# A change to a kernel

A Trainium2 kernel in Tile for eight cores. Each change is traced through the code before it is run; then its result is given, and at the end why.

## The inputs

From the reference program:

~~~python
kernel_name = 'mk_xattn_ffn_d1_seqx_r4_d366f7'
~~~

The reference program's inputs, by name, type and shape, before any split over the cores:

~~~text
x: bfloat16 [2, 1024, 256]
ctx_1024: bfloat16 [2, 77, 256]
L0_xattn_ln_m_g: bfloat16 [256]
L0_xattn_ln_m_b: bfloat16 [256]
L0_xattn_ln_l_g: bfloat16 [256]
L0_xattn_ln_l_b: bfloat16 [256]
L0_xattn_Wq: bfloat16 [256, 1024]
L0_xattn_Wkv: bfloat16 [256, 2048]
L0_xattn_Wout: bfloat16 [1024, 256]
L0_ffn_group_centroids: bfloat16 [8, 256]
L0_ffn_expert_centroids: bfloat16 [32, 256]
L0_ffn_bias: bfloat16 [32]
L0_ffn_wg: bfloat16 [32, 256, 512]
L0_ffn_wu: bfloat16 [32, 256, 512]
L0_ffn_wd: bfloat16 [32, 512, 256]
L0_ffn_sg: bfloat16 [256, 512]
L0_ffn_su: bfloat16 [256, 512]
L0_ffn_sd: bfloat16 [512, 256]
~~~

## The kernel

This version passes the check below.

~~~python
from concourse import mybir
import concourse.bass as bass
BF = mybir.dt.bfloat16
F16 = mybir.dt.float16
F32 = mybir.dt.float32
I32 = mybir.dt.int32
U32 = mybir.dt.uint32
ALU = mybir.AluOpType
ACT = mybir.ActivationFunctionType
AX = mybir.AxisListType
RG = [list(range(8))]
EPS = 1e-5
ALL = ("core_a", "core_b", "hbm")
NK = 1101
CAP = 320
def input_shard_spec():
    return {
        "x": (None, ALL, None),
        "L0_xattn_Wq": (None, ALL),
        "L0_ffn_wg": (ALL, None, None),
        "L0_ffn_wu": (ALL, None, None),
        "L0_ffn_wd": (ALL, None, None),
    }
def kernel(tc, ins, outs):
    nc = tc.nc
    out = outs[0]
    x = ins["x"]
    ctx = ins["ctx_1024"]
    PSUM = bass.MemoryType.PSUM
    with (
        tc.sbuf_pool(name="cst", bufs=1) as cst,
        tc.sbuf_pool(name="big", bufs=1) as big,
        tc.sbuf_pool(name="wk", bufs=3) as wk,
        tc.sbuf_pool(name="sm", bufs=4) as sm,
        tc.tile_pool(name="dr", bufs=1, space=bass.MemoryType.DRAM) as dr,
        tc.tile_pool(name="psS", bufs=2, space=PSUM) as psS,
        tc.tile_pool(name="psO", bufs=1, space=PSUM) as psO,
        tc.tile_pool(name="psM", bufs=2, space=PSUM) as psM,
    ):
        xs = big.tile([128, 2, 256], BF, name="xs")
        for b in range(2):
            (nc.sync, nc.scalar)[b].dma_start(out=xs[:, b, :], in_=x[b])
        pid = nc.sync.partition_id()
        xc = [big.tile([77, 256], BF, name=f"xc{b}") for b in range(2)]
        wq = big.tile([128, 2, 128], BF, name="wq")
        wk_ = big.tile([128, 2, 128], BF, name="wk_")
        wv = big.tile([128, 2, 128], BF, name="wv")
        wkv = ins["L0_xattn_Wkv"]
        gbb = cst.tile([128, 4, 2], BF, name="gbb")
        GB = ["ln_l_g", "ln_l_b", "ln_m_g", "ln_m_b"]
        for i in range(2):
            nc.scalar.dma_start(out=gbb[:, i, :], in_=ins["L0_xattn_" + GB[i]].rearrange("(c p) -> p c", p=128))
        nc.sync.dma_start(out=wk_[:], in_=wkv[:, bass.ds(pid * 128, 128)].rearrange("(c p) f -> p c f", p=128))
        nc.scalar.dma_start(out=wq[:], in_=ins["L0_xattn_Wq"].rearrange("(c p) f -> p c f", p=128))
        nc.sync.dma_start(out=wv[:], in_=wkv[:, bass.ds(pid * 128 + 1024, 128)].rearrange("(c p) f -> p c f", p=128))
        for b in range(2):
            nc.sync.dma_start(out=xc[b][:], in_=ctx[b])
        for i in range(2, 4):
            nc.sync.dma_start(out=gbb[:, i, :], in_=ins["L0_xattn_" + GB[i]].rearrange("(c p) -> p c", p=128))
        cen = cst.tile([40, 256], BF, name="cen")
        nc.sync.dma_start(out=cen[0:8, :], in_=ins["L0_ffn_group_centroids"][:, :])
        nc.sync.dma_start(out=cen[8:40, :], in_=ins["L0_ffn_expert_centroids"][:, :])
        biasb = cst.tile([128, 32], BF, name="biasb")
        nc.sync.dma_start(out=biasb[:], in_=ins["L0_ffn_bias"][:].unsqueeze(0).to_broadcast([128, 32]))
        wo = big.tile([128, 8, 256], BF, name="wo")
        sg = big.tile([128, 2, 512], BF, name="sg")
        su = big.tile([128, 2, 512], BF, name="su")
        sd = big.tile([128, 4, 256], BF, name="sd")
        wg = big.tile([128, 4, 2, 512], BF, name="wg")
        wu = big.tile([128, 4, 2, 512], BF, name="wu")
        wd = big.tile([128, 4, 4, 256], BF, name="wd")
        def bulk():
            loads = []
            loads.append(nc.sync.dma_start(out=wo[:], in_=ins["L0_xattn_Wout"].rearrange("(c p) f -> p c f", p=128)))
            loads.append(nc.sync.dma_start(out=sg[:], in_=ins["L0_ffn_sg"].rearrange("(c p) f -> p c f", p=128)))
            loads.append(nc.sync.dma_start(out=su[:], in_=ins["L0_ffn_su"].rearrange("(c p) f -> p c f", p=128)))
            loads.append(nc.sync.dma_start(out=sd[:], in_=ins["L0_ffn_sd"].rearrange("(c p) f -> p c f", p=128)))
            for e in range(4):
                loads.append(nc.sync.dma_start(out=wg[:, e], in_=ins["L0_ffn_wg"][e].rearrange("(c p) f -> p c f", p=128)))
                loads.append(nc.sync.dma_start(out=wu[:, e], in_=ins["L0_ffn_wu"][e].rearrange("(c p) f -> p c f", p=128)))
                loads.append(nc.sync.dma_start(out=wd[:, e], in_=ins["L0_ffn_wd"][e].rearrange("(c p) f -> p c f", p=128)))
            for d in loads:
                tc.add_manual_dep(d.ins, lead_end.ins.name, mybir.DependencyInfo(mybir.DependencyClass.Sync, mybir.DependencyReason.DATA), reason="behind the token exchange")
        warm = cst.tile([128, 512], BF, name="warm")
        nc.vector.memset(warm[:], 1.0)
        ones_b = warm[:, 0:128]
        onesf = cst.tile([128, 128], F32, name="onesf")
        nc.gpsimd.memset(onesf[:], 1.0)
        nhalf = cst.tile([128, 16], F32, name="nhalf")
        nc.vector.memset(nhalf[:], -0.5)
        idb = cst.tile([128, 128], BF, name="idb")
        nc.gpsimd.affine_select(out=idb[:], in_=ones_b, compare_op=ALU.is_equal, fill=0.0, base=0, pattern=[[-1, 128]], channel_multiplier=1)
        idf = cst.tile([128, 128], F32, name="idf")
        nc.gpsimd.affine_select(out=idf[:], in_=onesf[:], compare_op=ALU.is_equal, fill=0.0, base=0, pattern=[[-1, 128]], channel_multiplier=1)
        ut = cst.tile([128, 128], BF, name="ut")
        nc.gpsimd.affine_select(out=ut[:], in_=ones_b, compare_op=ALU.is_gt, fill=0.0, base=0, pattern=[[1, 128]], channel_multiplier=-1)
        actw = cst.tile([128, 1], F32, name="actw")
        nc.scalar.activation(out=actw[:], in_=nhalf[:, 0:1], func=ACT.Exp)
        tokf = cst.tile([128, 16], F32, name="tokf")
        iop = cst.tile([128, 320, 8], F16, name="iop")
        trash = cst.tile([128, 3], F32, name="trash")
        msk = cst.tile([128, 4, 8], F32, name="msk")
        val = [cst.tile([128, 4, 8, 3], F32, name=f"val{b}") for b in range(2)]
        part = dr.tile([2048 + 384, 256], BF, name="part")
        zt = big.tile([128, 2048], BF, name="zt")
        def iota_slots():
            nc.gpsimd.iota(iop[:], [[1, 320], [0, 8]], base=0, channel_multiplier=0, allow_small_or_imprecise_dtypes=True)
        def moe_consts():
            nc.gpsimd.iota(tokf[:], [[128, 16]], base=0, channel_multiplier=1, allow_small_or_imprecise_dtypes=True)
            nc.gpsimd.iota(trash[:], [[128, 3]], base=2048, channel_multiplier=1, allow_small_or_imprecise_dtypes=True)
            nc.gpsimd.memset(msk[:], 1.0)
            nc.gpsimd.memset(msk[:, :, 0:1], 0.0)
            for b in range(2):
                nc.gpsimd.memset(val[b][:], 1.0)
                for e in range(4):
                    nc.gpsimd.tensor_copy(val[b][:, e, :, 0], tokf[:, b * 8:b * 8 + 8])
        def zeros():
            nc.gpsimd.memset(zt[:], 0.0)
            for i in range(2):
                nc.sync.dma_start(out=part[i * 1024:(i + 1) * 1024, :].rearrange("(p a) f -> p (a f)", p=128), in_=zt[:])
            nc.sync.dma_start(out=part[2048:2432, :].rearrange("(p a) f -> p (a f)", p=128), in_=zt[:, 0:768])
        lt = [big.tile([128, 2, 128], BF, name=f"lt{b}") for b in range(2)]
        latT = [big.tile([128, 8, 2, 128], BF, name=f"latT{b}") for b in range(2)]
        oA = [big.tile([128, 8, 128], BF, name=f"oA{b}") for b in range(2)]
        xS = [big.tile([128, 8, 256], BF, name=f"xS{b}") for b in range(2)]
        gl = [big.tile([128, 8, 4], F32, name=f"gl{b}") for b in range(2)]
        gs = [big.tile([128, 8, 4], BF, name=f"gs{b}") for b in range(2)]
        ev = [big.tile([128, 8, 256], BF, name=f"ev{b}") for b in range(2)]
        fa = [big.tile([128, 8, 256], BF, name=f"fa{b}") for b in range(2)]
        landing = [t[:] for ts in (latT, oA, xS, gl, gs, ev, fa) for t in ts]
        meet = tc.collective(replica_groups=RG, shared_outs=landing, sems=len(landing))
        cc = meet.__enter__()
        slots_left = list(cc.sems)
        def xchg(dst, src, **kw):
            sem = slots_left.pop(0)
            inc = cc.remote_dma_broadcast_einops(dst, src, remote_sem=sem, **kw)
            cc.wait_inc(sem, inc, acquire=[dst])
        latC = [big.tile([128, 2, 77], BF, name=f"latC{b}") for b in range(2)]
        qTa = big.tile([128, 2048], BF, name="qTa")
        kTa = big.tile([128, 2 * NK], BF, name="kTa")
        vsa = big.tile([128, 2, 9, 2, 65], BF, name="vsa")
        qT = [qTa[:, b * 1024:b * 1024 + 1024] for b in range(2)]
        kT = [kTa[:, b * NK:b * NK + NK] for b in range(2)]
        vs = [vsa[:, b] for b in range(2)]
        for b in range(2):
            nc.gpsimd.memset(vs[b][:, :, :, 64:65], 1.0)
        gb = cst.tile([128, 4, 2], F32, name="gb")
        nc.vector.tensor_copy(gb[:, 0:2], gbb[:, 0:2])
        class Norm:
            def __init__(self, xsrc, nt, np_, c1, c0, tag):
                self.a = (xsrc, np_, c1, c0)
                self.st = sm.tile([128, 4, 6], F32, name="st" + tag)
                self.mv = sm.tile([128, 4, 2], F32, name="mv" + tag)
                self.vv = sm.tile([128, 4], F32, name="vv" + tag)
                self.rs = sm.tile([128, 4], F32, name="rs" + tag)
            def stat(self, *ts):
                xsrc, n, c1, c0 = self.a
                for t in ts:
                    nc.vector.bn_stats(out=self.st[:n, t], in_=xsrc(t))
            def rstd(self, t0, t1):
                xsrc, n, c1, c0 = self.a
                for t in range(t0, t1):
                    nc.vector.bn_aggr(out=self.mv[:n, t], in_=self.st[:n, t])
                nc.vector.tensor_scalar(out=self.vv[:n, t0:t1], in0=self.mv[:n, t0:t1, 1], scalar1=c1, scalar2=c0, op0=ALU.mult, op1=ALU.add)
                nc.gpsimd.tensor_tensor(out=self.rs[:n, t0:t1], in0=self.vv[:n, t0:t1], in1=nhalf[:n, t0:t1], op=ALU.pow)
            def zed(self, t):
                xsrc, n, c1, c0 = self.a
                z = wk.tile([128, 256], BF, name="z", bufs=6)
                nc.vector.tensor_scalar(out=z[:n], in0=xsrc(t), scalar1=self.mv[:n, t, 0:1], scalar2=self.rs[:n, t:t + 1], op0=ALU.subtract, op1=ALU.mult)
                return z
        def flip(pt, z, np_=128):
            for h in range(2):
                nc.tensor.transpose(pt[:, h, 0:np_], z[:np_, h * 128:(h + 1) * 128], idb[:np_, :np_])
        def aff(eng, dst, src, i0, h):
            if eng is nc.scalar:
                nc.scalar.activation(out=dst, in_=src, func=ACT.Identity, scale=gb[:, i0, h:h + 1], bias=gb[:, i0 + 1, h:h + 1])
            else:
                nc.vector.tensor_scalar(out=dst, in0=src, scalar1=gb[:, i0, h:h + 1], scalar2=gb[:, i0 + 1, h:h + 1], op0=ALU.mult, op1=ALU.add)
        def bank(tag):
            if tag == "pm":
                return psM.tile([128, 512], F32, name="pm", tag="pm")
            return psO.tile([128, 512], F32, name="pj", tag=tag)
        def qk_mm(b, w, g, tag="pm"):
            pp = bank(tag)
            for h in range(2):
                nc.tensor.matmul(pp[:], lhsT=w[:, h, :], rhs=latT[b][:, 4 * g:4 * g + 4, h, :], start=(h == 0), stop=(h == 1))
            return pp
        def q_cp(eng, b, g, pp):
            (nc.scalar.copy if eng is nc.scalar else nc.vector.tensor_copy)(out=qT[b][:, 512 * g:512 * g + 512], in_=pp[:])
        def k_cp(b, g, pp):
            return nc.vector.tensor_copy(kT[b][:, 512 * g:512 * g + 512], pp[:])
        def v_mm(b, g, tag="pm"):
            pv = bank(tag)
            for t in range(4):
                for h in range(2):
                    nc.tensor.matmul(pv[:, t * 128:(t + 1) * 128], lhsT=latT[b][:, g * 4 + t, h, :], rhs=wv[:, h, :], start=(h == 0), stop=(h == 1))
            return pv
        def v_cp(b, g, pv):
            nc.vector.tensor_copy(vs[b][:, g * 4:g * 4 + 4, :, 0:64], pv[:].rearrange("p (t h d) -> p t h d", t=4, h=2))
        def c_lat(b, z):
            pt = psM.tile([128, 2, 512], BF, name="pm", tag="pm")
            flip(pt, z, 77)
            for h in range(2):
                aff(nc.vector, latC[b][:, h, :], pt[:, h, 0:77], 2, h)
        def c_kv(b):
            pp = psM.tile([128, 512], F32, name="pm", tag="pm")
            for h in range(2):
                nc.tensor.matmul(pp[:, 256:333], lhsT=wk_[:, h, :], rhs=latC[b][:, h, :], start=(h == 0), stop=(h == 1))
            for h in range(2):
                nc.tensor.matmul(pp[:77, 0:128], lhsT=latC[b][:, h, :], rhs=wv[:, h, :], start=(h == 0), stop=(h == 1))
            nc.vector.tensor_copy(kT[b][:, 1024:NK], pp[:, 256:333])
            nc.vector.tensor_copy(vs[b][:77, 8, :, 0:64], pp[:77, 0:128].rearrange("p (h d) -> p h d", h=2))
        def warm_pe(n, pool=None):
            if pool is psS:
                fill = psS.tile([128, 2, 512], F32, name="ps")[:, 0, :]
            else:
                fill = psO.tile([128, 512], F32, name="fill", tag="po1")[:]
            for i in range(n):
                nc.tensor.matmul(fill, lhsT=warm[:, 0:128], rhs=warm[:], start=True, stop=True)
        nrm = [Norm(lambda t, b=b: xs[:, b, :], 1, 128, 1.0 + EPS, EPS * EPS, f"x{b}") for b in range(2)]
        nrc = Norm(lambda t: xc[t][:], 2, 77, 1.0, EPS, "c")
        def lead():
            for b in range(2):
                nrm[b].stat(0)
                nrm[b].rstd(0, 1)
            for b in range(2):
                z = nrm[b].zed(0)
                for h in range(2):
                    pt = psM.tile([128, 128], BF, name="pt", tag="pm") if h == 0 else psO.tile([128, 128], BF, name="pt", tag="po0")
                    nc.tensor.transpose(pt[:], z[:, h * 128:(h + 1) * 128], idb[:])
                    aff((nc.vector, nc.scalar)[h], lt[b][:, h, :], pt[:], 0, h)
                nrc.stat(b)
                warm_pe((2, 5)[b])
                xchg(latT[b][:], lt[b][:], repeat="R p h f -> S p R h f")
            nrc.rstd(0, 2)
            nc.vector.tensor_copy(gb[:, 2:4], gbb[:, 2:4])
            nc.gpsimd.memset(alt[:, 512:2048], 0.0)
            pq = qk_mm(0, wq, 0)
            pk = qk_mm(0, wk_, 0)
            pk1 = qk_mm(0, wk_, 1, "po0")
            q_cp(nc.scalar, 0, 0, pq)
            nc.vector.tensor_copy(kT[0][:, 0:128], pk[:, 0:128])
            nc.vector.tensor_copy(kT[0][:, 128:512], pk[:, 128:512])
            return k_cp(0, 1, pk1)
        def v_(b, g, tag="pm"):
            v_cp(b, g, v_mm(b, g, tag))
        def q_(b, g):
            q_cp(nc.vector, b, g, qk_mm(b, wq, g))
        def k_(b, g):
            k_cp(b, g, qk_mm(b, wk_, g))
        hb = cst.tile([128, 2], BF, name="hb")
        nc.gpsimd.memset(hb[:], 0.0)
        nc.gpsimd.memset(hb[0:64, 0:1], 1.0)
        nc.gpsimd.memset(hb[64:128, 1:2], 1.0)
        mx = cst.tile([128, 7], F32, name="mx")
        nc.gpsimd.memset(mx[:], 0.0)
        keep = cst.tile([128, 1], F32, name="keep")
        nc.gpsimd.memset(keep[:], 1.0)
        kid = cst.tile([128, 128], BF, name="kid")
        alt = big.tile([128, 2048], BF, name="alt")
        scr = big.tile([128, 2 * (NK + 1024)], BF, name="scr")
        flag = cst.tile([1, 1], I32, name="flag")
        SAFE = (8.0 * 60.0) ** 2
        def square(b, n, lo, hi, eng=nc.gpsimd):
            t = (kT, qT)[n][b]
            o = b * (NK + 1024) + n * NK
            eng.tensor_tensor(out=scr[:, o + lo:o + hi], in0=t[:, lo:hi], in1=t[:, lo:hi], op=ALU.mult)
        def norms(b, parts):
            pn = psM.tile([128, 17, 2], F32, name="pm", tag="pm")
            j = 0
            todo = []
            for n, t0, t1, col in parts:
                o = b * (NK + 1024) + n * NK
                rows = 77 if t0 == 8 else 128
                for t in range(t0, t1):
                    nc.tensor.matmul(pn[:rows, j + t - t0, :], lhsT=scr[:, o + t * 128:o + t * 128 + rows], rhs=hb[:], start=True, stop=True)
                todo.append((rows, j, j + t1 - t0, col))
                j += t1 - t0
            for rows, j0, j1, col in todo:
                nc.vector.tensor_reduce(out=mx[:rows, col:col + 1], in_=pn[:rows, j0:j1, :], axis=AX.XY, op=ALU.max)
        m1 = sm.tile([1, 7], F32, name="m1")
        m2 = sm.tile([1, 2], F32, name="m2")
        def verdict(part):
            if part == 0:
                nc.gpsimd.tensor_reduce(out=m1[:], in_=mx[:], axis=AX.C, op=ALU.max)
                return
            nc.vector.tensor_reduce(out=m2[:, 0:1], in_=m1[:, 0:4], axis=AX.X, op=ALU.max)
            nc.vector.tensor_reduce(out=m2[:, 1:2], in_=m1[:, 4:7], axis=AX.X, op=ALU.max)
            nc.vector.tensor_scalar(out=flag[:], in0=m2[:, 0:1], scalar1=m2[:, 1:2], scalar2=SAFE, op0=ALU.mult, op1=ALU.is_ge)
        def with_max():
            kc, qc = scr[:, 0:NK], scr[:, NK:NK + 512]
            wide = scr[:, NK + 513:NK + 513 + 2048].bitcast(F32)
            ex, mb = wide[:, 0:512], wide[:, 512:1024]
            vf = big.tile([128, 2, 9, 128], BF, name="vf")
            row = big.tile([1, 512], F32, name="row")
            rhl = big.tile([1, 2, 512], BF, name="rhl")
            oc = big.tile([128, 512], BF, name="oc")
            nc.vector.memset(vf[:], 1.0)
            v_(1, 1)
            def logits(h, c):
                nk = 128 if c < 8 else 77
                pf = psM.tile([128, 512], F32, name="pm", tag="pm")
                nc.tensor.matmul(pf[:nk], lhsT=kc[64 * h:64 * h + 64, c * 128:c * 128 + nk], rhs=qc[64 * h:64 * h + 64, :], start=True, stop=True)
                return nk, pf
            with tc.For_i(0, 4) as i:
                b = i // 2
                nc.vector.tensor_copy(kc, kTa[:, bass.ds(b * NK, NK)])
                nc.vector.tensor_copy(qc, qTa[:, bass.ds(i * 512, 512)])
                for h in range(2):
                    nc.vector.tensor_copy(vf[:, h, 0:8, 0:64].unsqueeze(1), vsa[:, bass.ds(b, 1), 0:8, h, 0:64])
                    nc.vector.tensor_copy(vf[:77, h, 8:9, 0:64].unsqueeze(1), vsa[:77, bass.ds(b, 1), 8:9, h, 0:64])
                for h in range(2):
                    for c in range(9):
                        nk, pf = logits(h, c)
                        if c == 0:
                            nc.vector.tensor_copy(ex, pf[:])
                        else:
                            nc.vector.tensor_tensor(out=ex[:nk], in0=pf[:nk], in1=ex[:nk], op=ALU.max)
                    nc.gpsimd.tensor_reduce(out=row[:], in_=ex, axis=AX.C, op=ALU.max)
                    nc.vector.tensor_copy(rhl[:, 0, :], row[:])
                    nc.vector.tensor_tensor(out=rhl[:, 1, :], in0=row[:], in1=rhl[:, 0, :], op=ALU.subtract)
                    pf = psM.tile([128, 512], F32, name="pm", tag="pm")
                    for j in range(2):
                        nc.tensor.matmul(pf[:], lhsT=ones_b[0:1, :], rhs=rhl[:, j, :], start=(j == 0), stop=(j == 1))
                    nc.vector.tensor_copy(mb, pf[:])
                    po = psO.tile([128, 512], F32, name="po", tag=f"po{h}")
                    for c in range(9):
                        nk, pf = logits(h, c)
                        nc.vector.tensor_tensor(out=ex[:nk], in0=pf[:nk], in1=mb[:nk], op=ALU.subtract)
                        pw = wk.tile([128, 512], BF, name="pw", bufs=1)
                        nc.scalar.activation(out=pw[:nk], in_=ex[:nk], func=ACT.Exp, scale=0.125)
                        nc.tensor.matmul(po[:], lhsT=vf[:nk, h, c, :], rhs=pw[:nk], start=(c == 0), stop=(c == 8))
                    nc.vector.reciprocal(out=mb[0:64], in_=po[64:128])
                    nc.vector.tensor_tensor(out=oc[64 * h:64 * h + 64], in0=po[0:64], in1=mb[0:64], op=ALU.mult)
                nc.vector.tensor_copy(alt[:, bass.ds(i * 512, 512)], oc[:])
            nc.vector.tensor_copy(oT[0][:, 0:512], alt[:, 0:512])
            nc.vector.memset(keep[:], 0.0)
            nc.vector.memset(ons[1][:], 0.0)
            nc.vector.memset(qT[1], 0.0)
            nc.vector.memset(pss[20][:], 0.0)
            for i in (18, 19):
                nc.vector.memset(pes[i][:], 1.0)
        oT = [big.tile([128, 1024], BF, name=f"oT{b}") for b in range(2)]
        pes = {}
        pos = {}
        ons = {}
        pss = {}
        def score(i):
            blk, c = divmod(i, 9)
            b, qb = divmod(blk, 2)
            nk = 128 if c < 8 else 77
            ps = psS.tile([128, 2, 512], F32, name="ps")
            for h in range(2):
                nc.tensor.matmul(ps[:nk, h, :], lhsT=kT[b][64 * h:64 * h + 64, c * 128:c * 128 + nk], rhs=qT[b][64 * h:64 * h + 64, qb * 512:(qb + 1) * 512], start=True, stop=True)
            pss[i] = ps
        def expo(i):
            nk = 128 if i % 9 < 8 else 77
            pe = wk.tile([128, 2, 512], BF, name="pe", bufs=5)
            nc.scalar.activation(out=pe[:nk], in_=pss[i][:nk], func=ACT.Exp, scale=0.125)
            pes[i] = pe
        last = {}
        def half(i, u):
            blk, c = divmod(i, 9)
            po, pe = pos[blk], pes[i]
            if last and last[0][0] != u and (c, u) != (0, 0):
                turn_ = nc.tensor.nop()
                for h in range(2):
                    tc.add_manual_dep(turn_.ins, last[h][1].ins.name, mybir.DependencyInfo(mybir.DependencyClass.Sync, mybir.DependencyReason.DATA), reason="one row tile at a time in a bank")
            for q in range(4):
                for h in range(2):
                    k0 = 64 * (h ^ u)
                    m = nc.tensor.matmul(po[h][:, q, :], lhsT=pe[k0:k0 + 64, h, q * 128:(q + 1) * 128], rhs=vs[blk // 2][k0:k0 + 64, c, h, :], start=(c == 0 and q == 0 and u == 0), stop=False, skip_group_check=True)
                    if q == 3:
                        last[h] = (u, m)
        def mix(i):
            blk, c = divmod(i, 9)
            b, qb = divmod(blk, 2)
            if c == 0:
                pos[blk] = [psO.tile([128, 4, 65], F32, name=f"po{h}") for h in range(2)]
            else:
                half(i - 1, c % 2)
                pes.pop(i - 1)
            if c < 8:
                half(i, c % 2)
                return
            po = pos[blk]
            pe = pes.pop(i)
            for h in range(2):
                for q in range(4):
                    nc.tensor.matmul(po[h][:, q, :], lhsT=pe[:77, h, q * 128:(q + 1) * 128], rhs=vs[b][:77, c, h, :], start=False, stop=True, skip_group_check=True)
            on = wk.tile([128, 4, 2, 64], BF, name="on")
            rc = sm.tile([128, 2, 4, 1], F32, name="rc")
            for h in range(2):
                nc.vector.reciprocal(out=rc[:, h], in_=po[h][:, :, 64:65])
            w = 2 if blk == 3 else 4
            for q in range(0, 4, w):
                for h in range(2):
                    nc.vector.tensor_tensor(out=on[:, q:q + w, h, :], in0=po[h][:, q:q + w, 0:64], in1=rc[:, h, q:q + w].to_broadcast([128, w, 64]), op=ALU.mult)
            ons[blk] = on
        def close(blk):
            b, qb = divmod(blk, 2)
            on = ons[blk]
            if blk == 3:
                for u in range(2):
                    pt = psM.tile([128, 256], F32, name="pm", tag="pm")
                    nc.tensor.matmul(pt[:], lhsT=idb[:], rhs=alt[:, 1536 + u * 256:1792 + u * 256], start=True, stop=False, skip_group_check=True)
                    for q in range(2):
                        nc.tensor.matmul(pt[:, q * 128:(q + 1) * 128], lhsT=on[:, 2 * u + q].rearrange("p h d -> p (h d)"), rhs=kid[:], start=False, stop=True, skip_group_check=True)
                    (nc.vector.tensor_copy, nc.scalar.copy)[u](out=oT[1][:, 512 + u * 256:768 + u * 256], in_=pt[:])
                return
            pt = psM.tile([128, 512], BF, name="pm", tag="pm")
            for q in range(4):
                nc.tensor.transpose(pt[:, q * 128:(q + 1) * 128], on[:, q].rearrange("p h d -> p (h d)"), idb[:])
            dst = oT[b][:, qb * 512:(qb + 1) * 512]
            if blk == 0:
                nc.vector.tensor_copy(dst, pt[:])
            else:
                nc.vector.scalar_tensor_tensor(out=dst, in0=pt[:], scalar=keep[:], in1=alt[:, blk * 512:blk * 512 + 512], op0=ALU.mult, op1=ALU.add)
        x1 = [big.tile([128, 256], F32, name=f"x1{b}") for b in range(2)]
        xfT = big.tile([128, 2, 256], BF, name="xfT")
        cT = cst.tile([128, 2, 40], F32, name="cT")
        xall = dr.tile([2048, 256], BF, name="xall")
        def centroids():
            cf = sm.tile([40, 256], F32, name="cf", bufs=1)
            cs = sm.tile([40, 1], F32, name="cs")
            cm = sm.tile([40, 1], F32, name="cm")
            cq = sm.tile([40, 256], F32, name="cq", bufs=1)
            nc.vector.tensor_copy(cf[:], cen[:])
            nc.vector.scalar_tensor_tensor(out=cq[:], in0=cf[:], scalar=1.0, in1=cf[:], op0=ALU.mult, op1=ALU.mult, accum_out=cs[:])
            nc.vector.tensor_reduce(out=cm[:], in_=cf[:], axis=AX.X, op=ALU.add)
            nc.vector.tensor_scalar(out=cs[:], in0=cs[:], scalar1=1e-24, scalar2=None, op0=ALU.max)
            nc.vector.tensor_scalar(out=cm[:], in0=cm[:], scalar1=1.0 / 256, scalar2=None, op0=ALU.mult)
            rc = sm.tile([40, 1], F32, name="crc")
            nc.gpsimd.tensor_tensor(out=rc[:], in0=cs[:], in1=nhalf[:40, 0:1], op=ALU.pow)
            yield
            nc.vector.tensor_scalar(out=cf[:], in0=cf[:], scalar1=cm[:], scalar2=rc[:], op0=ALU.subtract, op1=ALU.mult)
            yield
            pc = psM.tile([128, 2, 40], F32, name="pm", tag="pm")
            for h in range(2):
                nc.tensor.transpose(pc[:, h, :], cf[:, h * 128:(h + 1) * 128], idf[:40, :40])
            nc.vector.tensor_copy(cT[:], pc[:])
            yield
        def post(b):
            xchg(oA[b][:], oT[b][:], rearrange="R p (S f) -> S p R f")
            yield
            px = psM.tile([128, 256], F32, name="pm", tag="pm")
            for r in range(8):
                nc.tensor.matmul(px[:], lhsT=oA[b][:, r, :], rhs=wo[:, r, :], start=(r == 0), stop=(r == 7))
                if r == 3:
                    yield
            nc.vector.tensor_tensor(out=x1[b][:], in0=px[:], in1=xs[:, b, :], op=ALU.add)
            yield
            st = sm.tile([128, 6], F32, name="st1")
            mv = sm.tile([128, 2], F32, name="mv1")
            nc.vector.bn_stats(out=st[:], in_=x1[b][:])
            pt = psM.tile([128, 2, 128], F32, name="pm", tag="pm")
            for h in range(2):
                nc.tensor.transpose(pt[:, h, :], x1[b][:, h * 128:(h + 1) * 128], idf[:])
            nc.vector.bn_aggr(out=mv[:], in_=st[:])
            av = sm.tile([128, 3], F32, name="av")
            rn = sm.tile([128, 2], F32, name="rn")
            xT32 = sm.tile([128, 2, 128], F32, name="xT32", bufs=1)
            nc.vector.tensor_scalar(out=av[:, 2:3], in0=mv[:, 1:2], scalar1=1e-24, scalar2=1e-24 * EPS, op0=ALU.mult, op1=ALU.add)
            nc.vector.scalar_tensor_tensor(out=av[:, 1:2], in0=mv[:, 1:2], scalar=256.0, in1=av[:, 2:3], op0=ALU.mult, op1=ALU.max)
            nc.gpsimd.tensor_tensor(out=rn[:, 1:2], in0=av[:, 1:2], in1=nhalf[:, 0:1], op=ALU.pow)
            if b == 0:
                nc.vector.tensor_copy(xT32[:], pt[:])
            else:
                nc.scalar.copy(out=xT32[:], in_=pt[:])
            nc.vector.tensor_scalar(out=av[:, 0:1], in0=mv[:, 1:2], scalar1=EPS, scalar2=None, op0=ALU.add)
            nc.gpsimd.tensor_tensor(out=rn[:, 0:1], in0=av[:, 0:1], in1=nhalf[:, 0:1], op=ALU.pow)
            yield
            psc = psM.tile([128, 40], F32, name="pm", tag="pm")
            for h in range(2):
                nc.tensor.matmul(psc[:], lhsT=xT32[:, h, :], rhs=cT[:, h, :], start=(h == 0), stop=(h == 1))
            g8 = sm.tile([128, 8], F32, name="g8")
            nc.vector.max(out=g8[:], in_=psc[:, 0:8])
            pn = sm.tile([128, 8, 1], F32, name="pn")
            nc.vector.tensor_scalar(out=pn[:, :, 0], in0=psc[:, 0:8], scalar1=g8[:, 3:4], scalar2=-1e9, op0=ALU.is_lt, op1=ALU.mult)
            es = sm.tile([128, 8, 4], F32, name="es", bufs=2)
            ef = es[:].rearrange("p g e -> p (g e)")
            nc.vector.scalar_tensor_tensor(out=ef, in0=psc[:, 8:40], scalar=rn[:, 1:2], in1=biasb[:], op0=ALU.mult, op1=ALU.add)
            nc.vector.tensor_tensor(out=es[:], in0=es[:], in1=pn[:].to_broadcast([128, 8, 4]), op=ALU.add)
            m8 = sm.tile([128, 8], F32, name="m8")
            nc.vector.max(out=m8[:], in_=ef)
            sl32 = sm.tile([128, 32], BF, name="sl32", bufs=2)
            nc.vector.tensor_scalar(out=sl32[:], in0=ef, scalar1=m8[:, 3:4], scalar2=None, op0=ALU.is_ge)
            xchg(gs[b][:], sl32[:], rearrange="R p (S f) -> S p R f")
            yield
            dd = sm.tile([128, 32], F32, name="dd", bufs=2)
            nc.vector.tensor_scalar(out=dd[:], in0=ef, scalar1=m8[:, 0:1], scalar2=-69.0, op0=ALU.subtract, op1=ALU.max)
            xb = sm.tile([128, 256], BF, name="xb", bufs=2)
            nc.vector.tensor_scalar(out=xb[:], in0=x1[b][:], scalar1=mv[:, 0:1], scalar2=rn[:, 0:1], op0=ALU.subtract, op1=ALU.mult)
            xchg(xS[b][:], xb[:], repeat="R p f -> S p R f")
            nc.sync.dma_start(out=xall[b * 1024:(b + 1) * 1024, :].rearrange("(c p) f -> p c f", p=128), in_=xS[b][:])
            yield
            ptb = psM.tile([128, 2, 128], BF, name="pm", tag="pm")
            for h in range(2):
                nc.tensor.transpose(ptb[:, h, :], xb[:, h * 128:(h + 1) * 128], idb[:])
            yield
            ee = sm.tile([128, 32], F32, name="ee", bufs=2)
            nc.scalar.activation(out=ee[:], in_=dd[:], func=ACT.Exp)
            nc.vector.tensor_copy(xfT[:, :, b * 128:(b + 1) * 128], ptb[:])
            ssum = sm.tile([128, 1], F32, name="ssum")
            gu = sm.tile([128, 32], F32, name="gu", bufs=2)
            nc.vector.scalar_tensor_tensor(out=gu[:], in0=ef, scalar=m8[:, 3:4], in1=ee[:], op0=ALU.is_ge, op1=ALU.mult, accum_out=ssum[:])
            gt = sm.tile([128, 32], F32, name="gt", bufs=2)
            nc.vector.reciprocal(out=ssum[:], in_=ssum[:])
            nc.vector.tensor_scalar(out=gt[:], in0=gu[:], scalar1=ssum[:], scalar2=None, op0=ALU.mult)
            xchg(gl[b][:], gt[:], rearrange="R p (S f) -> S p R f")
            yield
        sel = [big.tile([128, 4, 8], BF, name=f"sel{b}") for b in range(2)]
        tot = big.tile([128, 4, 1], BF, name="tot")
        pos16 = [big.tile([128, 4, 8], F16, name=f"pos16{b}") for b in range(2)]
        lof = [big.tile([128, 4, 8], F16, name=f"lof{b}") for b in range(2)]
        hif = [big.tile([128, 4, 8, 1], F32, name=f"hif{b}") for b in range(2)]
        def slots(b):
            inc = big.tile([128, 4, 8], F32, name=f"inc{b}")
            exc = big.tile([128, 4, 8], BF, name=f"exc{b}")
            pen = big.tile([128, 4, 8], F32, name=f"pen{b}")
            posi = big.tile([128, 4, 8], I32, name=f"posi{b}")
            loi = big.tile([128, 4, 8], I32, name=f"loi{b}")
            hii = big.tile([128, 4, 8], I32, name=f"hii{b}")
            nc.vector.tensor_scalar(out=sel[b][:], in0=gs[b][:].rearrange("p r e -> p e r"), scalar1=0.5, scalar2=None, op0=ALU.is_gt)
            nc.vector.tensor_tensor_scan(out=inc[:].rearrange("p e c -> p (e c)"), data0=msk[:].rearrange("p e c -> p (e c)"), data1=sel[b][:].rearrange("p e c -> p (e c)"), initial=0.0, op0=ALU.mult, op1=ALU.add)
            nc.vector.tensor_tensor(out=exc[:], in0=inc[:], in1=sel[b][:], op=ALU.subtract)
            if b == 0:
                nc.vector.tensor_copy(tot[:], inc[:, :, 7:8])
            nc.vector.tensor_scalar(out=pen[:], in0=sel[b][:], scalar1=-4096.0, scalar2=4096.0, op0=ALU.mult, op1=ALU.add)
            yield
            pp = psM.tile([128, 4, 8], F32, name="pm", tag="pm")
            nc.tensor.matmul(pp[:], lhsT=ut[:], rhs=sel[b][:], start=True, stop=False)
            if b == 1:
                nc.tensor.matmul(pp[:], lhsT=ones_b, rhs=tot[:].to_broadcast([128, 4, 8]), start=False, stop=False)
            nc.tensor.matmul(pp[:], lhsT=ones_b, rhs=exc[:], start=False, stop=True)
            nc.vector.tensor_tensor(out=pos16[b][:], in0=pp[:], in1=pen[:], op=ALU.add)
            nc.vector.tensor_tensor(out=posi[:], in0=pp[:], in1=pen[:], op=ALU.add)
            yield
            nc.vector.tensor_scalar(out=loi[:], in0=posi[:], scalar1=127, scalar2=None, op0=ALU.bitwise_and)
            nc.vector.tensor_scalar(out=hii[:], in0=posi[:], scalar1=7, scalar2=None, op0=ALU.logical_shift_right)
            nc.vector.tensor_copy(lof[b][:], loi[:])
            nc.vector.tensor_copy(hif[b][:, :, :, 0], hii[:])
            nc.vector.tensor_copy(val[b][:, :, :, 1], gl[b][:].rearrange("p r e -> p e r"))
            yield
        def onehot(b, c0, c1):
            oh = wk.tile([128, 320, c1 - c0], F16, name="oh", tag=f"oh{c1 - c0}", bufs=2)
            nc.vector.tensor_tensor(out=oh[:], in0=iop[:, :, 0:c1 - c0], in1=pos16[b][:, 0, c0:c1].unsqueeze(1).to_broadcast([128, 320, c1 - c0]), op=ALU.is_equal)
            return oh
        def pick(xg0, oh, b, c0, c1):
            for h in range(2):
                for c in range(c0, c1):
                    nc.tensor.matmul(xg0[h][:], lhsT=xS[b][:, c, h * 128:(h + 1) * 128], rhs=oh[:, :, c - c0], start=(b == 0 and c == 0), stop=(b == 1 and c == 7))
        gidx = big.tile([128, 4, 3], I32, name="gidx")
        tr = big.tile([128, 4, 3], F32, name="tr")
        sidx = big.tile([128, 4, 3], I32, name="sidx")
        inf = big.tile([128, 4, 3, 3], F32, name="inf")
        xg = [None] + [big.tile([128, 3, 256], BF, name=f"xg{e}") for e in range(1, 4)]
        NS = (128, 128, 64)
        oab = {}
        def idx_hot(e, b):
            oa = wk.tile([128, 128, 8], F16, name="oa", bufs=4)
            ob = wk.tile([128, 8, 3, 3], F16, name="ob", bufs=4)
            nc.vector.tensor_tensor(out=oa[:], in0=iop[:, 0:128, :], in1=lof[b][:, e, :].unsqueeze(1).to_broadcast([128, 128, 8]), op=ALU.is_equal)
            for j in range(3):
                nc.vector.scalar_tensor_tensor(out=ob[:, :, j, :], in0=hif[b][:, e].to_broadcast([128, 8, 3]), scalar=float(j), in1=val[b][:, e], op0=ALU.is_equal, op1=ALU.mult)
            oab[e, b] = oa, ob
        def idx_mm(pi, e, b, first=False):
            oa, ob = oab[e, b]
            for c in range(8):
                nc.tensor.matmul(pi[:, e], lhsT=oa[:, :, c], rhs=ob[:, c], start=(first and c == 0), stop=(b == 1 and c == 7), skip_group_check=True)
        def idx_gather(pi, e):
            nc.vector.tensor_copy(gidx[:, e], pi[:, e, :, 0])
            for j in range(3):
                n = NS[j]
                nc.gpsimd.indirect_dma_start(out=xg[e][:n, j, :], out_offset=None, in_=xall[:], in_offset=bass.IndirectOffsetOnAxis(ap=gidx[:n, e, j:j + 1].bitcast(U32), axis=0))
        def idx_out(pi, e, n=1):
            ex = slice(e, e + n)
            nc.vector.tensor_copy(inf[:, ex], pi[:, ex])
            nc.vector.scalar_tensor_tensor(out=tr[:, ex], in0=inf[:, ex, :, 2], scalar=0.0, in1=trash[:].unsqueeze(1).to_broadcast([128, n, 3]), op0=ALU.is_equal, op1=ALU.mult)
            nc.vector.tensor_tensor(out=sidx[:, ex], in0=tr[:, ex], in1=inf[:, ex, :, 0], op=ALU.add)
        xgT = {}
        hT = {}
        def up_mm(w0, w1, rhs, n, hc):
            pg = psS.tile([128, 2, 512], F32, name="ps")
            for i, w in enumerate((w0, w1)):
                for h in range(2):
                    nc.tensor.matmul(pg[:, i, 0:n], lhsT=w[:, h, hc * 128:(hc + 1) * 128], rhs=rhs[:, h, :], start=(h == 0), stop=(h == 1))
            return pg
        def up_act(pg, n, out, hc):
            sl = wk.tile([128, 320], BF, name="sl")
            nc.scalar.activation(out=sl[:, 0:n], in_=pg[:, 0, 0:n], func=ACT.Silu)
            return lambda eng=nc.vector: eng.tensor_tensor(out=out[:, hc, :], in0=sl[:, 0:n], in1=pg[:, 1, 0:n], op=ALU.mult)
        def up_pool(pg, n, out, hc):
            sl = wk.tile([128, 256], BF, name="slp", bufs=2)
            uu = wk.tile([128, 256], F32, name="uu", bufs=1)
            nc.scalar.activation(out=sl[:, 0:n], in_=pg[:, 0, 0:n], func=ACT.Silu)
            nc.scalar.copy(out=uu[:, 0:n], in_=pg[:, 1, 0:n])
            nc.gpsimd.tensor_tensor(out=out[:, hc, :], in0=sl[:, 0:n], in1=uu[:, 0:n], op=ALU.mult)
        def up(w0, w1, rhs, n, out, hc):
            return up_act(up_mm(w0, w1, rhs, n, hc), n, out, hc)
        def up_banks(w0, w1, rhs, n, out, hc):
            pgs = [psO.tile([128, 512], F32, name="pg0", tag="po0"), psM.tile([128, 512], F32, name="pg1", tag="pm")]
            for pg, w in zip(pgs, (w0, w1)):
                for h in range(2):
                    nc.tensor.matmul(pg[:, 0:n], lhsT=w[:, h, hc * 128:(hc + 1) * 128], rhs=rhs[:, h, :], start=(h == 0), stop=(h == 1))
            sl = wk.tile([128, 320], BF, name="sl")
            nc.scalar.activation(out=sl[:, 0:n], in_=pgs[0][:, 0:n], func=ACT.Silu)
            return lambda: nc.vector.tensor_tensor(out=out[:, hc, :], in0=sl[:, 0:n], in1=pgs[1][:, 0:n], op=ALU.mult)
        def new_expert(e):
            xgT[e] = wk.tile([128, 2, 320], BF, name="xgT", bufs=2)
            hT[e] = wk.tile([128, 4, 320], BF, name="hT", bufs=2)
        def turn(e):
            new_expert(e)
            ptx = psM.tile([128, 2, 320], BF, name="pm", tag="pm")
            for j in range(3):
                n = NS[j]
                for h in range(2):
                    nc.tensor.transpose(ptx[:, h, j * 128:j * 128 + n], xg[e][:n, j, h * 128:(h + 1) * 128], idb[:n, :n])
            nc.vector.tensor_copy(xgT[e][:], ptx[:])
        def upe(e, hc):
            up(wg[:, e], wu[:, e], xgT[e], 320, hT[e], hc)()
        def up_pair(e, hc, c0, c1):
            n = c1 - c0
            pg = psS.tile([128, 2, 512], F32, name="ps")
            for i, w in enumerate((wg[:, e], wu[:, e])):
                for k in range(2):
                    for h in range(2):
                        nc.tensor.matmul(pg[:, i, k * n:(k + 1) * n], lhsT=w[:, h, (hc + k) * 128:(hc + k + 1) * 128], rhs=xgT[e][:, h, c0:c1], start=(h == 0), stop=(h == 1))
            sl = wk.tile([128, 384], BF, name="sl2", bufs=2)
            nc.scalar.activation(out=sl[:, 0:2 * n], in_=pg[:, 0, 0:2 * n], func=ACT.Silu)
            nc.vector.tensor_tensor(out=hT[e][:, hc:hc + 2, c0:c1], in0=sl[:, 0:2 * n].rearrange("p (k n) -> p k n", k=2), in1=pg[:, 1, 0:2 * n].rearrange("p (k n) -> p k n", k=2), op=ALU.mult)
        sent = {e: [] for e in range(4)}
        def down(e, *js):
            for j in js:
                n = NS[j]
                tag = (("pm", "po0", "pm"), ("po1", "pm", "po1"), ("po1", "pm", "po1"), ("po0", "po1", "pm"))[e][j]
                pyy = (psM if tag == "pm" else psO).tile([128, 256], F32, name="pyy", tag=tag)
                for hc in range(4):
                    nc.tensor.matmul(pyy[:n], lhsT=hT[e][:, hc, j * 128:j * 128 + n], rhs=wd[:, e, hc, :], start=(hc == 0), stop=(hc == 3))
                yb = wk.tile([128, 256], BF, name="yb", bufs=6)
                nc.scalar.activation(out=yb[:n], in_=pyy[:n], func=ACT.Copy, scale=inf[:n, e, j, 1:2])
                d = nc.gpsimd.indirect_dma_start(out=part[:], out_offset=bass.IndirectOffsetOnAxis(ap=sidx[:n, e, j:j + 1].bitcast(U32), axis=0), in_=yb[:n], in_offset=None, compute_op=ALU.add)
                for p in sent[e]:
                    tc.declare_no_dep(d.ins, p.ins, reason="rows of one expert are distinct")
                sent[e].append(d)
        LAG = 2
        q0 = post(0)
        q1 = post(1)
        ce = centroids()
        s0 = slots(0)
        s1 = slots(1)
        def step(gen, n=1):
            for _ in range(n):
                next(gen, None)
        ET = mybir.EngineType
        ENG = [ET.PE, ET.Activation, ET.DVE, ET.Pool]
        order = tc.manual_schedule(engines={ET.PE, ET.Activation, ET.DVE, ET.Pool})
        order.__enter__()
        warm_pe(7)
        lead_end = lead()
        bulk()
        K, Q = 0, 1
        zc = []
        plan = {
            0: [lambda: zc.extend(nrc.zed(b) for b in range(2)), zeros, iota_slots, lambda: square(0, K, 0, 512), lambda: square(0, K, 512, 1024), lambda: square(0, Q, 0, 512)],
            1: [lambda: v_(0, 0, "po1")],
            2: [lambda: c_lat(0, zc[0]), lambda: c_lat(1, zc[1])],
            3: [lambda: v_(0, 1)],
            5: [lambda: c_kv(0), lambda: c_kv(1), lambda: square(0, K, 1024, NK), lambda: square(1, K, 1024, NK)],
            6: [lambda: q_(0, 1), moe_consts, lambda: square(0, Q, 512, 1024)],
            7: [lambda: k_(1, 0), lambda: square(1, K, 0, 512)],
            9: [lambda: q_(1, 0), lambda: square(1, Q, 0, 512)],
            10: [lambda: k_(1, 1), lambda: square(1, K, 512, 1024)],
            12: [lambda: close(0)],
            13: [lambda: q_(1, 1), lambda: square(1, Q, 512, 1024, nc.vector)],
            15: [lambda: norms(0, [(K, 0, 8, 0), (K, 8, 9, 2), (Q, 0, 8, 4)]), lambda: norms(1, [(K, 0, 8, 1), (K, 8, 9, 3), (Q, 0, 4, 5), (Q, 4, 8, 6)]), lambda: verdict(0)],
            16: [lambda: verdict(1)],
            17: [lambda: v_(1, 0)],
            20: [lambda: close(1), lambda: step(q0)],
            21: [lambda: step(ce)],
            22: [lambda: v_(1, 1), lambda: nc.vector.tensor_scalar(out=kid[:], in0=idb[:], scalar1=keep[:], scalar2=None, op0=ALU.mult)],
            23: [lambda: step(ce)],
            24: [lambda: step(q0), lambda: step(ce)],
            25: [lambda: step(q0)],
            26: [lambda: step(q0)],
            28: [lambda: step(q0)],
            29: [lambda: step(q0)],
            30: [lambda: close(2)],
            31: [lambda: step(q0, 2)],
            32: [lambda: step(s0)],
            34: [lambda: step(s0, 2)],
        }
        early = {}
        for i in range(36 + LAG):
            if i < 36:
                score(i)
            if i == 20:
                unsafe = nc.values_load(flag[0:1, 0:1], min_val=0, max_val=1, skip_runtime_bounds_check_because="the result of a comparison")
                with tc.If(unsafe > 0, preferred_fallthrough_block=False):
                    with_max()
            if i < 36:
                expo(i)
            for f in early.get(i, ()):
                f()
            if i >= LAG:
                mix(i - LAG)
            for f in plan.get(i, ()):
                f()
            if i == 36:
                oh0 = onehot(0, 0, 8)
        shT = big.tile([128, 4, 256], BF, name="shT")
        def fill(n):
            f = psS.tile([128, 2, 512], F32, name="ps")
            for i in range(n):
                nc.tensor.matmul(f[:, 0, :], lhsT=warm[:, 0:128], rhs=warm[:], start=True, stop=True)
        def upx(e, hc):
            return up(wg[:, e], wu[:, e], xgT[e], 320, hT[e], hc)
        fill(3)
        close(3)
        step(q1)
        for e in (1, 2, 0):
            idx_hot(e, 0)
        xg0 = [psO.tile([128, 320], F32, name="xg0a", tag="po0"), psM.tile([128, 320], F32, name="xg0b", tag="pm")]
        pick(xg0, oh0[:, :, 0:5], 0, 0, 5)
        step(q1)
        step(q1)
        pick(xg0, oh0[:, :, 5:7], 0, 5, 7)
        step(q1)
        idx_hot(3, 0)
        pi = psO.tile([128, 4, 3, 3], F32, name="pi", tag="po1")
        idx_mm(pi, 1, 0, True)
        pick(xg0, oh0[:, :, 7:8], 0, 7, 8)
        step(q1)
        idx_mm(pi, 2, 0)
        idx_mm(pi, 0, 0)
        fill(3)
        step(q1)
        step(q1)
        step(q1)
        pg = [up_mm(sg, su, xfT, 256, hc) for hc in range(2)]
        for hc in range(2):
            up_pool(pg[hc], 256, shT, hc)
        step(s1, 2)
        oh1 = [onehot(1, 4 * u, 4 * u + 4) for u in range(2)]
        idx_mm(pi, 3, 0)
        up_pool(up_mm(sg, su, xfT, 256, 2), 256, shT, 2)
        for u in range(2):
            pick(xg0, oh1[u], 1, 4 * u, 4 * u + 4)
        step(s1)
        idx_hot(1, 1)
        idx_mm(pi, 1, 1)
        idx_hot(2, 1)
        new_expert(0)
        for h in range(2):
            nc.scalar.copy(out=xgT[0][:, h], in_=xg0[h][:])
        idx_gather(pi, 1)
        h0 = upx(0, 0)
        idx_mm(pi, 2, 1)
        idx_hot(0, 1)
        h1 = upx(0, 1)
        idx_gather(pi, 2)
        h0()
        idx_mm(pi, 0, 1)
        h2 = up_banks(wg[:, 0], wu[:, 0], xgT[0], 320, hT[0], 2)
        h1()
        h3 = upx(0, 3)
        idx_out(pi, 0)
        h2()
        h3()
        down(0, 0)
        idx_hot(3, 1)
        turn(1)
        down(0, 1)
        idx_out(pi, 1, 2)
        upe(1, 0)
        down(0, 2)
        upe(1, 1)
        idx_mm(pi, 3, 1)
        idx_gather(pi, 3)
        idx_out(pi, 3)
        upe(1, 2)
        turn(2)
        upe(1, 3)
        up_banks(sg, su, xfT, 256, shT, 3)()
        upe(2, 0)
        down(1, 0)
        upe(2, 1)
        down(1, 1)
        upe(2, 2)
        down(1, 2)
        turn(3)
        upe(2, 3)
        up_pair(3, 0, 0, 128)
        down(2, 0)
        up_pair(3, 2, 0, 128)
        down(2, 1, 2)
        up_pair(3, 0, 128, 320)
        up_pair(3, 2, 128, 320)
        down(3, 0, 1, 2)
        for b in range(2):
            xchg(ev[b][:], part[b * 1024:(b + 1) * 1024, :], rearrange="R (S p) f -> S p R f", sizes=dict(p=128))
        pys = [psO.tile([128, 256], F32, name="py", tag=f"po{b}") for b in range(2)]
        for b in range(2):
            for hc in range(4):
                nc.tensor.matmul(pys[b][:], lhsT=shT[:, hc, b * 128:(b + 1) * 128], rhs=sd[:, hc, :], start=(hc == 0), stop=False)
        warm_pe(16, psS)
        for b in range(2):
            for r in range(8):
                nc.tensor.matmul(pys[b][:], lhsT=idb[:], rhs=ev[b][:, r], start=False, stop=(r == 7))
            fin = wk.tile([128, 256], BF, name="fin")
            nc.vector.tensor_tensor(out=fin[:], in0=pys[b][:], in1=x1[b][:], op=ALU.add)
            xchg(fa[b][:], fin[:], repeat="R p f -> S p R f")
            nc.sync.dma_start(out=out[b].rearrange("(r p) f -> p r f", p=128), in_=fa[b][:])
        meet.__exit__(None, None, None)
        order.__exit__(None, None, None)
~~~

## The check

Each version is built for the chip and then run in the instruction-level simulator with its race detector on. The run must end, and the outputs must be finite and agree with the reference within bounds. A version can fail by a data race, a semaphore race, a deadlock, NaN or inf, wrong values, a read of memory that it has not written, or a refusal by the build. The simulator fills memory that was never written with NaN and refuses most reads of bytes that still belong to an earlier tile. Tile gives a tile its slot at its first write; tiles of one tag take their slots in the order in which the code first writes them, while other ready work may be reordered; a deadlock over slots is found when the kernel is built. The race detector takes semaphore waits and drains, with what follows from them, as order. Queue order serves between TensorE's matmuls and transposes, except in the row-tile case below; on another engine it does not order a compute instruction's write after an earlier compute instruction's read, whatever the distance. It also counts as data races, when nothing orders them, two engines on one PSUM bank and 32-partition quadrant, reads included; two matmuls from different row tiles of one tiling mode into one bank and quadrant; and two Pool instructions in which different Q7 cores both read or both write the same 16 partitions, the cores being counted from each operand's start partition. A wait on an engine's compute instruction covers its earlier compute instructions. Most reads of SBUF or PSUM bytes last written under another tensor's name are refused, padding included.

## Change 1, to the kernel above

~~~diff
--- before.py
+++ after.py
@@ -736,14 +736,13 @@
         fill(3)
         step(q1)
         step(q1)
+        step(s1, 2)
+        oh1 = [onehot(1, 0, 4)]
         step(q1)
-        pg = [up_mm(sg, su, xfT, 256, hc) for hc in range(2)]
-        for hc in range(2):
-            up_pool(pg[hc], 256, shT, hc)
-        step(s1, 2)
-        oh1 = [onehot(1, 4 * u, 4 * u + 4) for u in range(2)]
+        nc.scalar.activation(out=actw[:], in_=nhalf[:, 0:1], func=ACT.Silu)
+        oh1.append(onehot(1, 4, 8))
         idx_mm(pi, 3, 0)
-        up_pool(up_mm(sg, su, xfT, 256, 2), 256, shT, 2)
+        fill(3)
         for u in range(2):
             pick(xg0, oh1[u], 1, 4 * u, 4 * u + 4)
         step(s1)
@@ -799,11 +798,13 @@
         down(3, 0, 1, 2)
         for b in range(2):
             xchg(ev[b][:], part[b * 1024:(b + 1) * 1024, :], rearrange="R (S p) f -> S p R f", sizes=dict(p=128))
+        for hc in range(3):
+            up(sg, su, xfT, 256, shT, hc)()
         pys = [psO.tile([128, 256], F32, name="py", tag=f"po{b}") for b in range(2)]
         for b in range(2):
             for hc in range(4):
                 nc.tensor.matmul(pys[b][:], lhsT=shT[:, hc, b * 128:(b + 1) * 128], rhs=sd[:, hc, :], start=(hc == 0), stop=False)
-        warm_pe(16, psS)
+        warm_pe(5, psS)
         for b in range(2):
             for r in range(8):
                 nc.tensor.matmul(pys[b][:], lhsT=idb[:], rhs=ev[b][:, r], start=False, stop=(r == 7))
~~~

### Trace

1. The hunks.
 - Hunk 1a: `step(s1, 2)` and `oh1 = [onehot(1, 0, 4)]` move in front of the last of three `step(q1)` calls. This touches gs[1], sel[1], inc/exc/pen/posi, pos16[1], tag "oh4", and one psM "pm" tile (`pp`).
 - Hunk 1b: the two `up_mm`/`up_pool` pairs for hc 0 and 1 go. A one-column Silu into `actw` comes in, then `oh1.append(onehot(1, 4, 8))`.
 - Hunk 1c: the third `up_pool` (hc 2) becomes `fill(3)` on psS.
 - Hunk 2: after the `ev` exchanges, `up(sg, su, xfT, 256, shT, hc)()` runs for hc 0..2 on psS, tag "sl" and shT. `warm_pe(16, psS)` becomes 5.

2. Which part of `post(1)` does each `step(q1)` run? Counting yields: (1) oA exchange; (2) `px` r 0..3; (3) r 4..7 and x1; (4) statistics and `pt`; (5) `psc`, `ef`, `sl32`, gs exchange; (6) dd, xb, xS exchange; (7) the two `ptb` transposes; (8) ee, the copy of `ptb` into xfT, gt, gl exchange. Of q0 and q1, `plan` steps only q0.
 The tail runs 1 after `close(3)`, 2 and 3 after the first pick, 4 after the second, 5 after the third. After `fill(3)` it now runs 6 and 7, then `step(s1, 2)` and one onehot, and only then 8.

3. Are the data of the first two parts of `slots(1)` ready there? Part one reads gs[1], exchanged in part 5 of q1. It also reads msk from the loop. Part two reads `ut`, sel[1], exc, `tot` (written by `slots(0)` in the plan at 32) and pen. Part three, which reads `gl[b]`, stays at the later `step(s1)`, after part 8. All inputs are in place, under the names that wrote them.

4. Which psM slots are held when part two of `slots(1)` writes `pp`? psM has bufs=2, and every tile here has tag "pm".
 - `xg0 = [psO.tile(... tag="po0"), psM.tile([128, 320], F32, name="xg0b", tag="pm")]` gets its slot at the first pick (b=0, c=0, start=True). Its last access is `nc.scalar.copy(out=xgT[0][:, h], in_=xg0[h][:])`, well after the b=1 picks. One slot is thus taken through this whole stretch.
 - The other slot serves px, pt, psc and ptb in turn: px ends with the x1 add in part 3, pt with the xT32 copy in part 4, and psc with the `ef` operation in part 5.
 - In part 7 the transposes `nc.tensor.transpose(ptb[:, h, :], xb[...], idb[:])` first write ptb, which takes that other slot. Its only reader is `nc.vector.tensor_copy(xfT[:, :, b * 128:(b + 1) * 128], ptb[:])`, in part 8.

 So after part 7 both slots are in use: xg0b and ptb.

5. Before the change part 8 was issued before `step(s1, 2)`. The DVE copy released ptb, and pp took the slot. Now the order at this place, with real operations, is:
 - PE: ptb transposes; `pp` matmuls `lhsT=ut[:]`, tot, exc; later picks.
 - DVE: sel, scan, exc, pen; `tensor_tensor(out=pos16[b][:], in0=pp[:] ...)`; posi; onehot(1, 0, 4); and only then, from part 8, the xfT copy out of ptb.

 The first `pp` matmul needs a pm slot. Can xg0b give its slot? Its Activation copy needs the b=1 picks. Those need oh1, which needs pos16[1], which needs pp. That path closes on itself. Can ptb give its slot? Its release needs the xfT copy on DVE, which stands behind the pos16 add that reads pp.

6. Could DVE take the xfT copy before the pos16 add, since the copy depends only on ptb? The tail is inside `order = tc.manual_schedule(engines={ET.PE, ET.Activation, ET.DVE, ET.Pool})`, exited on the last line. DVE is in the set, so its instructions are kept in the written order. The code elsewhere is laid out on that footing: `h0()` is called before `h1`'s successors, and `h1()` precedes `h3 = upx(0, 3)`, because psS has two slots. The body of `manual_schedule` is not printed, but its name and that layout point one way. Engine queues on VectorE are strict FIFO, by the Trainium skill's PSUM page, but that alone does not fix the order in which the build places the copy and the pos16 add.
 The cycle is then: pp matmul waits for ptb's release; the release waits for the xfT copy; the copy is behind pos16 on DVE; pos16 waits for the pp matmul.

7. Does `fill(3)` or the dropped `up_mm` alter this? They use psS, so they do not touch pm.

8. The remaining places. `actw` is a [128, 1] F32 SBUF tile, already written by an Exp on the same engine and never read; nhalf was written by the memset. Legal operands. The two onehots use tag "oh4" with bufs=2, as before, so the count of tiles is unchanged.

9. The removed `up_pool` calls wrote shT hc 0..2. The new `up` calls write the same columns before the `pys` matmuls read `shT[:, hc, ...]`; hc 3 still comes from `up_banks`. xfT is complete long before, written by part 8 of q0 and q1. Tag "sl" is [128, 320], so 256 columns fit, and DVE multiplies a PSUM operand by an SBUF one, as for the experts. With psS at two slots, each `up(...)()` reads its tile before the next pair is needed. `warm_pe(5, psS)` still takes one psS tile. Nothing is found here.

10. Weighing: the slot cycle around pp, ptb and xg0b follows from the written order on PE and DVE, on every schedule that keeps that order. The other moved and added lines hold up. A cycle over slots is met when the kernel is built, ahead of anything that could go wrong in running. The forecast is a deadlock; the residual doubt is whether the unprinted manual schedule might let the DVE copy move ahead.

Verdict before the run: it deadlocks (chance of passing: 6 in 100).

### Result

The version deadlocked.

~~~text
concourse.bass_interp.DeadlockException: Deadlock detected!
Tile pm_1790 (needed by I-1791, InstMatmult from kernel.py::532) is waiting for a slot of tag 'pm' (without tag= or offset=, a tile's tag is its name) of pool 'psM' (bufs=2); all of that tag's slots are held by pm_1777, xg0b_1676.
If the tiles on a line above must be live at the same time, raise bufs= for their tag or give some of them another tag.
Core 0, ins I-1792, InstMatmult from kernel.py::534 deadlocked waiting for instruction I-1791, InstMatmult from kernel.py::532 to start in instruction I-1792
Core 0, ins I-1793, InstMatmult from kernel.py::535 deadlocked waiting for instruction I-1792, InstMatmult from kernel.py::534 to start in instruction I-1793
Core 0, ins I-1794, InstTensorTensor from kernel.py::536 deadlocked waiting for instruction I-1793, InstMatmult from kernel.py::535 to complete in instruction I-1794
Core 0, ins I-1795, InstTensorTensor from kernel.py::537 deadlocked waiting for instruction I-1794, InstTensorTensor from kernel.py::536 to start in instruction I-1795
Core 0, ins I-1797, InstTensorTensor from kernel.py::547 deadlocked waiting for instruction I-1794, InstTensorTensor from kernel.py::536 to complete in instruction I-1797
Core 0, ins I-1797, InstTensorTensor from kernel.py::547 deadlocked waiting for instruction I-1795, InstTensorTensor from kernel.py::537 to start in instruction I-1797
Core 0, ins I-1800, InstTensorCopy from kernel.py::503 deadlocked waiting for instruction I-1797, InstTensorTensor from kernel.py::547 to start in instruction I-1800
Core 0, ins I-1803, InstTensorScalarPtr from kernel.py::506 deadlocked waiting for instruction I-1800, InstTensorCopy from kernel.py::503 to start in instruction I-1803
Core 0, ins I-1805, InstReciprocal from kernel.py::508 deadlocked waiting for instruction I-1803, InstTensorScalarPtr from kernel.py::506 to complete in instruction I-1805
Core 0, ins I-1806, InstTensorScalarPtr from kernel.py
~~~

## Trying a fix

Steps 4 to 6 found this: pm_1790 is `pp`, first written by I-1791; pm_1777 is `ptb`; I-1794 is the pos16 add and I-1800 the xfT copy. The early `step(s1, 2)` must precede the `ptb` transposes, so that `pp` is released before `ptb` is written.

~~~diff
--- before.py
+++ after.py
@@ -736,7 +736,7 @@
         fill(3)
         step(q1)
-        step(q1)
         step(s1, 2)
         oh1 = [onehot(1, 0, 4)]
+        step(q1)
         step(q1)
         nc.scalar.activation(out=actw[:], in_=nhalf[:, 0:1], func=ACT.Silu)
~~~

After part 6 of q1 only xg0b holds a pm slot, so `pp` takes the other one. The pos16 and posi adds release it before `ptb` needs it, and part 8 then releases `ptb`. The inputs `gs[1]` and `tot` are already produced; `gl[1]` is still read after part 8. Slot counts and space do not grow. The late `up` calls on psS could hide a second fault, but each tile is consumed before its slot is needed again. Chance of passing: 90 in 100.

The patched version passed the check.

The run confirms that with `pp` written and read before the `ptb` transposes the build finds no cycle, and that the late `up` calls hid no second fault; it was not run on a chip. The patch cures the fault. Part 7 of q1 now comes after the slot work and the first one-hot. "Must precede" is too strong: leaving part 8 before `step(s1, 2)`, as in the passing kernel, also breaks the cycle. The message also offers another tag or more bufs; psS (four banks), psO (two) and psM (two) already fill the eight banks of PSUM, so more bufs or a new tag would need a bank freed elsewhere, while an existing tag with a free slot would not.

## Why change 1 failed

The rule, from the message and the check's slot setup: a tile's first write waits for a free slot of its tag, so when all slots are held, at least one of them must have a last use that does not stand, in a kept engine order or through its inputs, behind an instruction that waits for that first write.

The passing kernel ran part 8 of q1 before `step(s1, 2)`, so `ptb` had been read out when `pp` was first written.

On a chip. The build stops while the instructions are being ordered, so no program exists and nothing reaches a chip.

On a chip. The build stops while the instructions are being ordered, so no program exists and nothing reaches a chip.

The trace in hindsight. The forecast was right. Steps 4 and 5 decided it.

One supporting remark in step 6 is false: "because psS has two slots" as the reason why `h1()` precedes `h3 = upx(0, 3)`. `h0()` has already freed one psS slot and `h2` uses `up_banks`, so h3 would find a slot without `h1()`.

Step 6 also guessed at the unprinted body of `manual_schedule`. The message settles that doubt: its DVE lines wait for earlier ones "to start", so the written order was kept. The patched version leaves the late `up` calls of step 9 as they were and passes, which agrees with that step.

To carry over. When a generator step is moved ahead of another inside a manually ordered schedule, list the live tiles of each PSUM tag at the new place, and if all its slots are held, check that the last use which frees one of them does not stand behind an instruction that waits, directly or through others, for the new tile's first write.
